# A change to a kernel

A Trainium2 kernel in raw Bass for eight cores. Each change is traced through the code before it is run; then its result is given, and at the end why.

## The inputs

From the reference program:

~~~python
kernel_name = 'mk_seq_postln_d1_jaxref_2048_ff2b0a'
def setup_inputs(seed: int = 0):
    np.random.seed(seed)
    _w = jnp.asarray
    def _L0_attn_setup():
        import jax, jax.numpy as jnp
        import numpy as np
        H = 16
        KVH = 4
        D = 128
        HID = 2048
        EPS = 1e-06
        GROUPS = H // KVH
        def elu_plus_one(x):
            return jax.nn.elu(x) + 1.0
        def _repeat_kv(x, b, s):
            x = x.reshape(b, s, KVH, 1, D)
            x = jnp.broadcast_to(x, (b, s, KVH, GROUPS, D))
            return x.reshape(b, s, H * D)
        def _split_heads(x, b, s, nh):
            return x.reshape(b, s, nh, D).transpose(0, 2, 1, 3)
        key = jax.random.key(seed)
        ks = jax.random.split(key, 8)
        s = 0.02
        return {'hidden_states': jax.random.normal(ks[0], (2, 4096, HID), jnp.float32), 'Wq': jax.random.normal(ks[1], (H * D, HID), jnp.float32) * s, 'bq': jnp.zeros((H * D,), jnp.float32), 'Wk': jax.random.normal(ks[2], (KVH * D, HID), jnp.float32) * s, 'bk': jnp.zeros((KVH * D,), jnp.float32), 'Wv': jax.random.normal(ks[3], (KVH * D, HID), jnp.float32) * s, 'bv': jnp.zeros((KVH * D,), jnp.float32), 'Wo': jax.random.normal(ks[4], (HID, H * D), jnp.float32) * s}
    _L0_attn_in = _L0_attn_setup()
    def _L0_ffn_setup():
        import jax, jax.numpy as jnp
        import numpy as np
        D_MODEL = 2048
        D_FF = 8192
        def absmean_quant(w):
            scale = jnp.mean(jnp.abs(w))
            mask = (jnp.abs(w) >= scale * 0.7).astype(w.dtype)
            return jnp.sign(w) * mask
        key = jax.random.key(seed)
        k_x, k_w1, k_w2 = jax.random.split(key, 3)
        x = jax.random.normal(k_x, (4, 4096, D_MODEL), dtype=jnp.float32)
        w1 = jax.random.normal(k_w1, (D_FF, D_MODEL), dtype=jnp.float32)
        b1 = jnp.zeros((D_FF,), dtype=jnp.float32)
        w2 = jax.random.normal(k_w2, (D_MODEL, D_FF), dtype=jnp.float32)
        b2 = jnp.zeros((D_MODEL,), dtype=jnp.float32)
        return {'x': x, 'w1': w1, 'b1': b1, 'w2': w2, 'b2': b2}
    _L0_ffn_in = _L0_ffn_setup()
    _d = {
        "L0_attn_hidden_states": _L0_attn_in["hidden_states"],
        "L0_attn_Wq": _L0_attn_in["Wq"],
        "L0_attn_bq": _L0_attn_in["bq"],
        "L0_attn_Wk": _L0_attn_in["Wk"],
        "L0_attn_bk": _L0_attn_in["bk"],
        "L0_attn_Wv": _L0_attn_in["Wv"],
        "L0_attn_bv": _L0_attn_in["bv"],
        "L0_attn_Wo": _L0_attn_in["Wo"],
        "L0_ffn_w1": _L0_ffn_in["w1"],
        "L0_ffn_b1": _L0_ffn_in["b1"],
        "L0_ffn_w2": _L0_ffn_in["w2"],
        "L0_ffn_b2": _L0_ffn_in["b2"],
    }
    _x0 = _d["L0_attn_hidden_states"]
    _d["L0_attn_hidden_states"] = jax.random.normal(jax.random.fold_in(jax.random.key(seed), 1), (4, 4096, 2048), dtype=_x0.dtype)
    del _x0
    return _d
~~~

## The kernel

This version passes the check below. Parts that the changes do not touch are left out, as marked.

~~~python
import contextlib
import numpy as np
import concourse.bass as bass
import concourse.mybir as mybir
from concourse.bass_utils import run_bass_kernel_spmd
F32 = mybir.dt.float32
BF16 = mybir.dt.bfloat16
FP8 = mybir.dt.float8e4
AF = mybir.ActivationFunctionType
ALU = mybir.AluOpType
EPS_ATTN = 1e-6
EPS_LN = 1e-5
CBAR = float(np.float32(0.7978845608))
K2048 = CBAR * 2048.0
C24 = float(2.0 ** -24)
C07 = float(np.float32(0.7))
KB = 1024
NSC = 32
NCH = 16
NFC = 64
W_KV0 = 6
NW_KV = 22
NW_Q = 32
NW_WO = 14
NW_ATT = NW_KV + NW_Q
NW_FULL = NW_ATT + NW_WO
NW_HALF = 2 * (128 - NW_FULL)
NW_ALL = NW_FULL + NW_HALF
NW_COL2 = NW_ALL - 64
NU = 64
NU_CL = 4
THR2_QUAD = 58
def w_behind_kv(sc):
    a = sc - W_KV0
    return range(a, a + 1) if 0 <= a < NW_KV else range(0)
def w_behind_q(n):
    return range(NW_KV + n // 2, NW_KV + (n + 1) // 2)
def w_behind_wo(i):
    a = NW_ATT + i // 3
    return range(a, a + 1) if i % 3 == 0 and i < 3 * NW_WO else range(0)
def w_behind_u(u):
    n = THR2_QUAD - 2
    return range(NW_HALF * min(u, n) // n, NW_HALF * min(u + 1, n) // n)
def w_slot(i):
    return i % 2 if i < NW_ATT else (i - NW_ATT) % 3
QORD = [(ic, t) for ic in range(13) for t in range(4)]
QORD += [(ic, t) for t in range(4) for ic in range(13, 16)]
ITEMS = [(0, 0), (0, 1), (1, 0), (1, 1), (0, 2), (0, 3), (1, 2), (1, 3)]
ITEMS += [(c, g) for c in range(2, NCH) for g in range(4)]
LAST = {c: ITEMS.index((c, 3)) for c in range(NCH)}
ENDS = {i: c for c, i in LAST.items()}
WO_BANK = [7, 1, 2, 0]
CL_BANK = [[3, 1, 2, 0], [4, 7, 5, 6], [0, 1, 2, 3], [4, 5, 6, 7]]
F2_BANK = [[4, 5, 6, 7], [0, 1, 2, 3]]
THR1_ITEM = 34
W1_PRE = 4
PRE_ITEM = [48, 52, 56, 60]
W2_PRE = 3
def build_nc():
    nc = bass.Bass("TRN2", target_bir_lowering=False)
    es = contextlib.ExitStack()
    def din(name, shape):
        return nc.dram_tensor(name, shape, F32, kind="ExternalInput").ap()
# ... lines 64 to 70 left out
    w2h = din("w2h", [4, 16, 128, 2048])
# ... lines 72 to 76 left out
    out = nc.dram_tensor("out", [2048, 2048], F32, kind="ExternalOutput").ap()
    x1s = nc.dram_tensor("x1s", [16, 128, 2048], F32, kind="Internal").ap()
    hd = nc.dram_tensor("hd", [2, 2, 128, 64 * 512], BF16, kind="Internal").ap()
    zs = nc.dram_tensor("zs", [16, 128, 2048], F32, kind="Internal").ap()
    w2qd = nc.dram_tensor("w2qd", [4, 128, 64 * 512], FP8, kind="Internal").ap()
    R1 = nc.alloc_sbuf_tensor("R1", [128, 32768], BF16)
    R3 = nc.alloc_sbuf_tensor("R3", [128, 32768], BF16)
    RW = nc.alloc_sbuf_tensor("RW", [128, 16384], BF16)
    MA = nc.alloc_sbuf_tensor("MA", [128, 4096], F32)
    MB = nc.alloc_sbuf_tensor("MB", [128, 4096], F32)
    MC = nc.alloc_sbuf_tensor("MC", [128, 3072], F32)
    r1, r1f = R1.ap(), R1.bitcast(F32).ap()
    r3, r3f, r38 = R3.ap(), R3.bitcast(F32).ap(), R3.bitcast(FP8).ap()
    rw, rwf, rw8 = RW.ap(), RW.bitcast(F32).ap(), RW.bitcast(FP8).ap()
    maf, mab = MA.ap(), MA.bitcast(BF16).ap()
    mbf, mbb, mb8 = MB.ap(), MB.bitcast(BF16).ap(), MB.bitcast(FP8).ap()
    mcf, mcb, mc8 = MC.ap(), MC.bitcast(BF16).ap(), MC.bitcast(FP8).ap()
    ident = nc.alloc_sbuf_tensor("ident", [128, 128], BF16).ap()
    kvsb = nc.alloc_sbuf_tensor("kvsb", [128, 512], BF16).ap()
    ksrep = nc.alloc_sbuf_tensor("ksrep", [128, 512], BF16).ap()
    bq_sb = nc.alloc_sbuf_tensor("bq_sb", [128, 16], F32).ap()
    bq1_sb = nc.alloc_sbuf_tensor("bq1_sb", [128, 16], F32).ap()
    b1_sb = nc.alloc_sbuf_tensor("b1_sb", [128, 64], F32).ap()
    stats = nc.alloc_sbuf_tensor("stats", [128, 8 * 24], F32).ap()
    mv = nc.alloc_sbuf_tensor("mv", [128, 16], F32).ap()
    lnv = nc.alloc_sbuf_tensor("lnv", [128, 8], F32).ap()
    rstd = nc.alloc_sbuf_tensor("rstd", [128, 8], F32).ap()
    thr = nc.alloc_sbuf_tensor("thr", [128, 8], F32).ap()
    c_none = nc.alloc_sbuf_tensor("c_none", [128, 1], F32).ap()
    c_eps_at = nc.alloc_sbuf_tensor("c_eps_at", [128, 1], F32).ap()
    c_eps_ln = nc.alloc_sbuf_tensor("c_eps_ln", [128, 1], F32).ap()
    PBt = [nc.alloc_psum_tensor(f"PB{i}", [128, 512], F32) for i in range(8)]
    PB = [t.ap() for t in PBt]
    PBb = [t.bitcast(BF16).ap() for t in PBt]
    def x_oth(blk, dc):
        return r3[:, blk * 8192 + dc * 512: blk * 8192 + (dc + 1) * 512]
    def x_own(t, dc):
        return r1[:, t * 8192 + dc * 512: t * 8192 + (dc + 1) * 512]
    def x_quarter(blk, q):
        base = r3 if blk < 4 else r1
        o = (blk % 4) * 8192 + q * 2048
        return base[:, o:o + 2048]
    def wk_sb(dc):
        return rw[:, dc * 512:(dc + 1) * 512]
    def wv_sb(dc):
        return rw[:, 8192 + dc * 512: 8192 + (dc + 1) * 512]
    def stage(j):
        return maf[:, j * 2048:(j + 1) * 2048] if j < 2 else mbf[:, 0:2048]
    def wq_sb(ic):
        o = (ic % 3) * 2048
        return mbb[:, o:o + 2048]
    bk1bc, bvbc = mbf[:, 2048:2560], mbf[:, 2560:3072]
    b8t = mb8[:, 8 * KB:10 * KB]
    def kb1(sc):
        return mbf[:, 3072 + (sc % 2) * 512: 3072 + (sc % 2 + 1) * 512]
    def ek(sc):
        return mcf[:, (sc % 2) * 512:(sc % 2 + 1) * 512]
    def sk_sb(sc):
        return mcb[:, 2048 + (sc % 2) * 512: 2048 + (sc % 2 + 1) * 512]
    def sv_sb(sc):
        o = 4096 + (sc % 2) * 516
        return mcb[:, o:o + 516]
    def stage_half(u):
        o = (0, 1024, 3072)[u % 3]
        return mbf[:, o:o + 1024]
# ... lines 142 to 144 left out
    def eq(n):
        return kb1(n)
    def rn(m):
        return ek(m)
    def sq_sb(n):
        return mcb[:, 2048 + (n % 4) * 512: 2048 + (n % 4 + 1) * 512]
    def attn(t, ic):
        return r3[:, t * 8192 + ic * 512: t * 8192 + (ic + 1) * 512]
    def attn_chunk(c, ic):
        o = (c // 4) * 8192 + ic * 512 + (c % 4) * 128
        return r3[:, o:o + 128]
    def x1T_chunk(c, half):
        v = r3.rearrange("p (t dc s) -> p t dc s", t=4, dc=16)
        return v[:, c // 4, half * 8:(half + 1) * 8, (c % 4) * 128:(c % 4 + 1) * 128]
    def wo_sb(ic, g):
        base, o = (rw, 0) if g < 2 else (r1, 0)
        o += ic * 1024 + (g % 2) * 512
        return base[:, o:o + 512]
    def wo_pair(half, pr):
        base, o = (rw, 0) if half == 0 else (r1, 0)
        return base[:, o + pr * 2048: o + (pr + 1) * 2048]
    def yslot(c):
        o = 8192 + (c % 3) * 2048
        return r1f[:, o:o + 2048]
    b2bc = r1f[:, 14336:16384]
    x1bf = mbb[:, 6144:8192]
    def w1q_sb(k):
        return mc8[:, (k % 4) * 2048:(k % 4 + 1) * 2048]
    def zt(i):
        return mcf[:, 2048 + (i % 2) * 512: 2048 + (i % 2 + 1) * 512]
    def w2q_sb(s, g, q):
        if s == 0 and g == 0 and q < W2_PRE:
            return mb8[:, (10 + 2 * q) * KB:(12 + 2 * q) * KB]
        return r38[:, q * 2048:(q + 1) * 2048]
    def w_half_block(fc, hf):
        return w1q_sb(fc)[:, hf * 1024:(hf + 1) * 1024]
    def w_sum(j, i):
        o = (j % 2) * 5120 + i * 1024
        return rw8[:, o:o + 1024]
    def xblk(P, hf, th):
        o = (2 * P + th) * 8192 + hf * 4096
        return r3[:, o:o + 4096]
    def xsum(P, i):
        o = (P * 3 + i) * 4096
        return r1[:, o:o + 4096]
    def tq(u, i):
        o = 2560 + ((u % 2) * 4 + i) * 512
        return rwf[:, o:o + 512]
    def hb(P, half, par):
        base, o = (rw, 13312) if P == 0 else (r1, 30720)
        o += half * 1024 + par * 512
        return base[:, o:o + 512]
    def hb_half(P, half):
        base, o = (rw, 13312) if P == 0 else (r1, 30720)
        return base[:, o + half * 1024: o + (half + 1) * 1024]
    def hid(fc, half):
        if half == 0:
            o = (24576 + fc * 512) if fc < 12 else (fc - 12) * 512 if fc < 60 else 30720 + (fc - 60) * 512
            return r1[:, o:o + 512]
        if fc < 32:
            return rw[:, fc * 512:(fc + 1) * 512]
        return r3[:, 16384 + (fc - 32) * 512: 16384 + (fc - 31) * 512]
    def hid_rows(a, b, half):
        base, o = (r1, (24576 + a * 512) if a < 12 else (a - 12) * 512 if a < 60 else 30720) if half == 0 else (
            (rw, a * 512) if a < 32 else (r3, 16384 + (a - 32) * 512))
        return base[:, o:o + (b - a) * 512]
    def zre(c):
        return stage(c % 3)
    zbuf = stage
    def st(c, g):
        return stats[:, (c % 8) * 24 + g * 6:(c % 8) * 24 + (g + 1) * 6]
    def st_all(c):
        return stats[:, (c % 8) * 24:(c % 8 + 1) * 24]
    def sem(name):
        return es.enter_context(nc.semaphore(name))
    def sems(name, n):
        return [sem(f"{name}{i}") for i in range(n)]
    d_bq, d_b1, d_bk, d_bv, d_b2 = [sem(n) for n in ("d_bq", "d_b1", "d_bk", "d_bv", "d_b2")]
    d_wk, d_wv, d_x0 = sems("d_wk", 4), sems("d_wv", 4), sems("d_x0_", 4)
    d_x = sems("d_x", 8)
    d_st = sems("d_st", 3)
    d_h = sems("d_h", 3)
    d_wq = sems("d_wq", 3)
    d_wo = sems("d_wo", 2)
    d_yi, d_y, d_x1 = sems("d_yi", 3), sems("d_y", 3), sems("d_x1_", 3)
    d_w2s = sems("d_w2s", 2)
    d_hs = sems("d_hs", 4)
    d_ha, d_hb = sems("d_ha", 4), sems("d_hb", 4)
# ... lines 233 to 235 left out
    t_k, t_v, t_kv, t_q, t_n, t_qk, t_wo, t_tr, t_thr, t_cl, t_m, t_w2, t_z = [
        sem(n) for n in ("t_k", "t_v", "t_kv", "t_q", "t_n", "t_qk", "t_wo", "t_tr", "t_thr",
                         "t_cl", "t_m", "t_w2", "t_z")]
    (v_init, v_kb, v_sk, v_sv, v_kvev, v_m, v_sq, v_at, v_y, v_bn, v_ag, v_x1, v_xb, v_thr,
     v_b, v_w1, v_w2, v_z, v_bz, v_ln, v_lt, v_bs, v_q) = [
        sem(n) for n in ("v_init", "v_kb", "v_sk", "v_sv", "v_kvev", "v_m", "v_sq", "v_at", "v_y",
                         "v_bn", "v_ag", "v_x1", "v_xb", "v_thr", "v_b", "v_w1", "v_w2", "v_z",
                         "v_bz", "v_ln", "v_lt", "v_bs", "v_q")]
    a_e, a_abs, a_eq, a_l, a_r, a_x1T, a_ls, a_rs, a_h, a_c, a_ls2, a_rs2 = [
        sem(n) for n in ("a_e", "a_abs", "a_eq", "a_l", "a_r", "a_x1T", "a_ls", "a_rs", "a_h",
                         "a_c", "a_ls2", "a_rs2")]
    p_id, p_b2, p_bs, p_q, p_c = [sem(n) for n in ("p_id", "p_b2", "p_bs", "p_q", "p_c")]
    M1, M4, M5, M6, M7, M2, M3 = range(1, 8)
    def n_m(u, i):
        return 7 * (u - NU_CL) + i
    C1, C4, C5 = 1, 2, 3
    def n_c(u, i):
        return 3 * (u - NU_CL) + i
    VD, VG, VH, VF, VC21, VC12 = range(1, 7)
    def n_q(u, i):
        return 6 * (u - NU_CL) + i
    HF, H21, H12, H22 = range(1, 5)
    def n_h(u, i):
        return 4 * u + i
    def n_hs(j):
        return 16 * (j + 1)
    Q5, Q1, Q6, Q7, Q2 = range(1, 6)
    def n_qs(j, i):
        return 5 * (j - NU_CL // 2) + i
    def n_pc(u):
        return 2 * (u - NU_CL) + 2
    def m_bank(u, i):
        return (n_m(u, i) - 1) % 8
    THR2_BANK = m_bank(THR2_QUAD, M7)
    N_THR = [0, 5, 11]
    N_W = [16 * (1 + sum(w_slot(b) == w_slot(i) for b in range(i))) for i in range(NW_FULL)]
    W_PREV = [max([b for b in range(i) if w_slot(b) == w_slot(i)], default=-1) for i in range(NW_FULL)]
    N_ST = [sum(w_slot(b) == j for b in range(NW_FULL)) for j in range(3)]
    def w_tile(i):
        return w1h[i] if i < 64 else w2h[(i - 64) // 16, (i - 64) % 16]
    def w_half(u):
        return w_tile(NW_FULL + u // 2)[:, (u % 2) * 1024:(u % 2 + 1) * 1024]
    def w1_load_no(k):
        return 16 * (N_ST[k % 2] + k // 2 + 1)
    def w2_load_no(r):
        return 16 * (N_ST[r % 3] + (32 if r % 3 < 2 else 0) + r // 3 + 1)
    def n_zst(i):
        return 16 * (i // 2 + 1)
    def sync_program(e):
# ... lines 285 to 289 left out
        def load_hid(P, half, a, b, signal):
            e.wait_ge(d_hs[2 * P + half], n_hs((b - 1) // 2))
            e.dma_start(out=hid_rows(a, b, half),
                        in_=hd[P, half, :, a * 512:b * 512]).then_inc(signal, 16)
        def load_w(i):
            if W_PREV[i] >= 0:
                e.wait_ge(a_abs, W_PREV[i] + 1)
            e.dma_start(out=stage(w_slot(i)), in_=w_tile(i)).then_inc(d_st[w_slot(i)], 16)
# ... lines 298 to 309 left out
        def load_w1(k):
            if k >= 2:
                e.wait_ge(v_w1, k - 1)
            else:
                e.wait_ge(a_abs, NW_FULL - 1 + k)
            e.dma_start(out=stage(k % 2), in_=w1h[k]).then_inc(d_st[k % 2], 16)
        def load_half(u):
            if u < 2:
                e.wait_ge(a_abs, NW_FULL)
            elif u == 2:
                e.wait_ge(t_tr, 2 * NCH)
            else:
                e.wait_ge(a_abs, NW_FULL + u - 2)
            e.dma_start(out=stage_half(u), in_=w_half(u)).then_inc(d_h[u % 3], 16)
        for k in range(5):
            load_w1(k)
        for h in range(3):
            load_half(h)
        for u in range(NU):
            if 5 + u < NFC and u >= 1:
                load_w1(4 + u)
            for h in w_behind_u(u - 1) if u >= 1 else ():
                if h + 3 < NW_HALF:
                    load_half(h + 3)
            if u == 32:
                load_hid(0, 0, 0, 12, d_ha[0])
        load_w1(NFC - 1)
        def load_w2(r):
            if r < 2:
                e.wait_ge(v_w1, 63 + r)
            elif r == 2:
                e.wait_ge(a_abs, NW_ALL)
            else:
                e.wait_ge(v_w2, r - 2)
            e.dma_start(out=stage(r % 3), in_=w2h[r // 16, r % 16]).then_inc(d_st[r % 3], 16)
        for r in range(3):
            load_w2(r)
        e.wait_ge(t_m, n_m(62, M3))
        load_hid(0, 0, 12, 36, d_ha[1])
        load_w2(3)
        e.wait_ge(t_m, n_m(63, M3))
        load_hid(0, 0, 36, 60, d_ha[2])
        load_w2(4)
        e.wait_ge(d_hs[2], n_hs(31))
        e.wait_ge(d_hs[3], n_hs(31))
        load_hid(0, 0, 60, 64, d_ha[3])
        e.wait_ge(v_q, n_q(63, VC12))
        e.wait_ge(p_c, n_pc(63))
        e.wait_ge(a_h, n_h(63, H22))
        e.wait_ge(d_hs[1], n_hs(31))
        for i in range(4):
            load_w2(5 + i)
            load_hid(0, 1, 16 * i, 16 * i + 16, d_hb[i])
        for r in range(9, 64):
            load_w2(r)
        e.wait_ge(t_z, 28)
        load_hid(1, 0, 0, 12, d_ha[0])
# ... lines 367 to 369 left out
        def reload_w2(g, qt):
            if qt < 3:
                e.wait_ge(t_w2, 15 * (3 + g) + 4 * (qt + 1))
            else:
                e.wait_ge(t_z, 8 * (4 + g))
            e.dma_start(out=r38[:, qt * 8192:(qt + 1) * 8192],
                        in_=w2qd[g, :, qt * 8192:(qt + 1) * 8192]).then_inc(d_w2l[qt], 16)
# ... lines 377 to 387 left out
    def gpsimd_program(e):
# ... lines 389 to 431 left out
        def sum_block(j, i):
            a11, a12 = w_half_block(2 * j, 0), w_half_block(2 * j, 1)
            a21, a22 = w_half_block(2 * j + 1, 0), w_half_block(2 * j + 1, 1)
            if i == Q5:
                e.wait_ge(v_w1, 2 * j + 1)
                if j >= 4:
                    e.wait_ge(t_m, n_m(2 * (j - 2) + 1, M3))
                e.tensor_tensor(w_sum(j, 0), a11, a12, ALU.add, saturate=False).then_inc(p_q)
            else:
                if i == Q1:
                    e.wait_ge(v_w1, 2 * j + 2)
                x, y, op, k = {Q1: (a11, a22, ALU.add, 1), Q6: (a21, a11, ALU.subtract, 2),
                               Q7: (a12, a22, ALU.subtract, 3), Q2: (a21, a22, ALU.add, 4)}[i]
                e.tensor_tensor(w_sum(j, k), x, y, op, saturate=False).then_inc(p_q)
        def last_sums(u):
            e.wait_ge(v_q, n_q(u, VC12))
            e.tensor_tensor(tq(u, 3), tq(u, 3), tq(u, 2), ALU.add).then_inc(p_c)
            e.wait_ge(p_c, n_pc(u) - 1)
            e.tensor_tensor(tq(u, 3), tq(u, 3), tq(u, 1), ALU.subtract).then_inc(p_c)
        for i in (Q5, Q1, Q6, Q7, Q2):
            sum_block(2, i)
        for u in range(NU_CL, NU):
            j, P = u // 2, u % 2
            if u > NU_CL:
                last_sums(u - 1)
            if j + 1 < 32:
                for i in (Q5,) if P == 0 else (Q1, Q6, Q7, Q2):
                    sum_block(j + 1, i)
        last_sums(NU - 1)
        def store_w2(g, q):
            e.wait_ge(v_w2, g * 16 + q + 1)
            e.dma_start(out=w2qd[g, :, q * 2048:(q + 1) * 2048],
                        in_=w2q_sb(0, g, q)).then_inc(d_w2s[g % 2], 16)
        def store_z(s, g, c):
            i = s * 32 + g * 8 + c
            e.wait_ge(v_z, i + 1)
            e.dma_start(out=zs[s * 8 + c, :, g * 512:(g + 1) * 512], in_=zt(i)).then_inc(d_zs[i % 2], 16)
# ... lines 469 to 503 left out
    def tensor_program(e):
        def kv_products(sc):
            e.wait_ge(v_sk, sc + 1)
            e.wait_ge(v_sv, sc + 1)
            for h in range(4):
                ins = e.matmul(PB[4 + h][:, 0:129], sk_sb(sc)[:, h * 128:(h + 1) * 128],
                               sv_sb(sc)[:, h * 129:(h + 1) * 129],
                               start=(sc == 0), stop=(sc == NSC - 1))
            ins.then_inc(t_kv)
# ... lines 513 to 575 left out
        def threshold(no, bank):
            e.wait_ge(v_thr, N_THR[no] + no + 2)
            e.matmul(PB[bank][:, 0:1], ones, thr[:, 6:7], start=True, stop=True).then_inc(t_thr)
# ... lines 579 to 622 left out
        def product(u, i, w, x):
            for dc in range(8):
                ins = e.matmul(PB[m_bank(u, i)], w[:, dc * 128:(dc + 1) * 128], x[:, dc * 512:(dc + 1) * 512],
                               start=(dc == 0), stop=(dc == 7))
            ins.then_inc(t_m)
        for u in range(NU_CL, NU):
            j, P = u // 2, u % 2
            first = u == NU_CL
            if u == THR2_QUAD:
                e.wait_ge(v_q, n_q(u - 1, VH))
                threshold(1, THR2_BANK)
            if P == 0:
                e.wait_ge(p_q, n_qs(j, Q1))
            if u < NU_CL + 2:
                e.wait_ge(v_bs, 2 * P + 2)
            if first:
                e.wait_ge(a_h, 12)
            elif u >= NU_CL + 2:
                e.wait_ge(v_q, n_q(u - 2, VC12))
            product(u, M1, w_sum(j, 1), xsum(P, 0))
            if u < NU_CL + 2:
                e.wait_ge(v_bs, 4 + 2 * P + 2)
            if not first:
                e.wait_ge(a_c, n_c(u - 1, C1))
            product(u, M4, w_half_block(2 * j + 1, 1), xblk(P, 1, 0))
            if not first:
                e.wait_ge(a_c, n_c(u - 1, C4))
            product(u, M5, w_sum(j, 0), xblk(P, 1, 1))
            if P == 0:
                e.wait_ge(p_q, n_qs(j, Q6))
            if u < NU_CL + 2:
                e.wait_ge(p_bs, P + 1)
            if not first:
                e.wait_ge(a_c, n_c(u - 1, C5))
            product(u, M6, w_sum(j, 2), xsum(P, 1))
            if P == 0:
                e.wait_ge(p_q, n_qs(j, Q7))
            if u == THR2_QUAD:
                e.wait_ge(v_thr, N_THR[2])
            if first:
                e.wait_ge(a_h, 16)
            else:
                e.wait_ge(v_q, n_q(u - 1, VH))
            product(u, M7, w_sum(j, 3), xsum(P, 2))
            if P == 0:
                e.wait_ge(p_q, n_qs(j, Q2))
            if not first:
                e.wait_ge(v_q, n_q(u - 1, VF))
            product(u, M2, w_sum(j, 4), xblk(P, 0, 0))
            if not first:
                e.wait_ge(v_q, n_q(u - 1, VC21))
            product(u, M3, w_half_block(2 * j, 0), xblk(P, 0, 1))
        for s in range(2):
            for g in range(4 if s == 0 else 3):
                for P in range(2):
                    p = s * 8 + 2 * g + P
                    for q in range(16):
# ... lines 680 to 688 left out
                        for j in range(4):
                            fc = 4 * q + j
                            for cc in range(4):
                                if fc == 0:
                                    if p >= 2:
                                        e.wait_ge(v_z, 4 * (p - 2) + cc + 1)
                                    elif p == 0:
                                        e.wait_ge(v_q, n_q(62, VC12))
                                        e.wait_ge(a_c, n_c(63, C5))
                                    elif cc == 0:
                                        e.wait_ge(v_q, n_q(63, VC12))
                                ins = e.matmul(PB[F2_BANK[P][cc]], hid(fc, P)[:, cc * 128:(cc + 1) * 128],
                                               w2q_sb(s, g, q)[:, j * 512:(j + 1) * 512],
                                               start=(fc == 0), stop=(fc == 63))
# ... lines 703 to 718 left out
    def vector_program(e):
# ... lines 720 to 750 left out
        def normalise(m):
            e.wait_ge(t_qk, m + 1)
            e.wait_ge(a_r, m + 1)
            e.tensor_tensor(attn(QORD[m][1], QORD[m][0]), PB[3 + m % 2], rn(m), ALU.mult).then_inc(v_at)
        e.wait_ge(v_sv, NSC)
        for n, (ic, t) in enumerate(QORD):
# ... lines 757 to 761 left out
            e.scalar_tensor_tensor(sq_sb(n), PB[n % 3], bq1_sb[:, ic:ic + 1], eq(n),
                                   ALU.add, ALU.max).then_inc(v_sq)
            if n >= 3:
                normalise(n - 3)
        normalise(61)
        def make_threshold(no):
            b = N_THR[no] + no
            if no == 0:
                e.wait_ge(a_abs, 64)
                res = wres[:, 0:64]
                e.tensor_scalar(res, wsum[:, 0:64], -K2048, None, ALU.add).then_inc(v_thr)
            else:
                nf = NW_FULL - 64
                res = wres
                e.wait_ge(a_abs, NW_ALL)
                e.tensor_scalar(res[:, 0:nf], wsum[:, 64:NW_FULL], -K2048, None, ALU.add).then_inc(v_thr)
                e.tensor_scalar(res[:, nf:], wsum[:, NW_FULL:], -K2048 / 2, None, ALU.add).then_inc(v_thr)
            e.wait_ge(v_thr, b + 1)
            e.reduce_sum(thr[:, 6:7], res, mybir.AxisListType.X).then_inc(v_thr)
            e.wait_ge(t_thr, no + 1)
            bank = 4 if no == 0 else THR2_BANK
            e.tensor_scalar(thr[:, 4:5], PB[bank][:, 0:1], C24, CBAR, ALU.mult, ALU.add).then_inc(v_thr)
            e.wait_ge(v_thr, b + 3)
            e.tensor_scalar(thr[:, 2 * no + 1:2 * no + 2], thr[:, 4:5], C07, None, ALU.mult).then_inc(v_thr)
            e.wait_ge(v_thr, b + 4)
            e.tensor_scalar(thr[:, 2 * no:2 * no + 1], thr[:, 2 * no + 1:2 * no + 2], -1.0, None,
                            ALU.mult).then_inc(v_thr)
            e.wait_ge(v_thr, b + 5)
        def ternary(dst, src, no, nb, signal):
            if nb >= 1:
                e.wait_ge(*last_tern[0])
            e.tensor_single_scalar(b8t, src, thr[:, 2 * no:2 * no + 1], ALU.is_le,
                                   saturate=False).then_inc(v_b)
            e.wait_ge(v_b, nb + 1)
            e.scalar_tensor_tensor(dst, src, thr[:, 2 * no + 1:2 * no + 2], b8t,
                                   ALU.is_ge, ALU.subtract, saturate=False).then_inc(signal)
        last_tern = [None]
        def tern_w1(k):
            e.wait_ge(d_st[k % 2], w1_load_no(k))
            if 4 <= k < 8:
                e.wait_ge(t_cl, 8 * (k // 2 - 1))
            elif k >= 8:
                e.wait_ge(t_m, n_m(2 * (k // 2 - 2) + 1, M3))
            ternary(w1q_sb(k), stage(k % 2), 0, k, v_w1)
            last_tern[0] = (v_w1, k + 1)
        def tern_w2(g, q):
            r = g * 16 + q
            e.wait_ge(d_st[r % 3], w2_load_no(r))
            if g >= 1:
                if q == 0:
                    e.wait_ge(d_w2s[(g - 1) % 2], 256 * ((g - 1) // 2 + 1))
                if q < 15:
                    e.wait_ge(t_w2, 15 * (g - 1) + q + 1)
                else:
                    e.wait_ge(t_z, 8 * g)
            elif q == 0:
                e.wait_ge(a_abs, NW_ALL)
            elif q == W2_PRE:
                e.wait_ge(t_m, n_m(62, M3))
            ternary(w2q_sb(0, g, q), stage(r % 3), 1, 64 + r, v_w2)
            last_tern[0] = (v_w2, r + 1)
        def bn_item(j):
            c, g = ITEMS[j]
            e.wait_ge(v_y, j + 1)
            e.bn_stats(st(c, g), yslot(c)[:, g * 512:(g + 1) * 512]).then_inc(v_bn)
            if j in ENDS:
                e.wait_ge(v_bn, j + 1)
                if c >= 2:
                    e.wait_ge(a_rs, c - 1)
                e.bn_aggr(mv[:, 2 * (c % 2):2 * (c % 2) + 2], st_all(c)).then_inc(v_ag)
        def finish_chunk(c):
            e.wait_ge(a_rs, c + 1)
            e.tensor_scalar(yslot(c), yslot(c), mv[:, 2 * (c % 2):2 * (c % 2) + 1],
                            rstd[:, c % 2:c % 2 + 1], ALU.subtract, ALU.mult).then_inc(v_x1)
            e.wait_ge(v_x1, c + 1)
            if c >= 1:
                e.wait_ge(t_tr, 2 * c)
            else:
                e.wait_ge(v_sq, 64)
            e.tensor_copy(x1bf, yslot(c)).then_inc(v_xb)
        for i, (c, g) in enumerate(ITEMS):
# ... lines 843 to 852 left out
                bn_item(i - 1)
            if i - 2 in ENDS:
                finish_chunk(ENDS[i - 2])
            if i == THR1_ITEM - 1:
                make_threshold(0)
            if i in PRE_ITEM:
                tern_w1(PRE_ITEM.index(i))
        bn_item(63)
# ... lines 861 to 871 left out
        for P in range(2):
            e.wait_ge(t_cl, 12 + 4 * P)
            e.wait_ge(p_bs, P + 1)
            e.tensor_tensor(xblk(P, 0, 1), xblk(P, 0, 1), xblk(P, 1, 1), ALU.subtract).then_inc(v_bs)
            e.tensor_tensor(xblk(P, 1, 0), xblk(P, 1, 0), xblk(P, 0, 0), ALU.subtract).then_inc(v_bs)
        def sum_c12(u):
            e.wait_ge(t_m, n_m(u, M3))
            e.tensor_tensor(tq(u, 2), PB[m_bank(u, M3)], tq(u, 2), ALU.add).then_inc(v_q)
        for u in range(NU_CL, NU):
            j, P = u // 2, u % 2
            if u > NU_CL:
                sum_c12(u - 1)
            if u == THR2_QUAD:
                make_threshold(1)
            if j + 1 < 32:
                tern_w1(2 * (j + 1) + P)
            elif u == NU - 1:
                tern_w2(0, 0)
            e.wait_ge(a_c, n_c(u, C5))
            if u >= NU_CL + 2:
                e.wait_ge(a_h, n_h(u - 2, H22))
            e.tensor_tensor(tq(u, 3), tq(u, 1), tq(u, 2), ALU.subtract).then_inc(v_q)
            e.wait_ge(v_q, n_q(u, VD))
            e.tensor_tensor(tq(u, 0), tq(u, 0), tq(u, 3), ALU.add).then_inc(v_q)
            e.wait_ge(t_m, n_m(u, M6))
            e.wait_ge(v_q, n_q(u, VG))
            e.tensor_tensor(tq(u, 3), PB[m_bank(u, M6)], tq(u, 0), ALU.add).then_inc(v_q)
            e.wait_ge(t_m, n_m(u, M7))
            e.wait_ge(v_q, n_q(u, VH))
            e.tensor_tensor(tq(u, 0), PB[m_bank(u, M7)], tq(u, 0), ALU.add).then_inc(v_q)
            e.wait_ge(t_m, n_m(u, M2))
            e.tensor_tensor(tq(u, 1), PB[m_bank(u, M2)], tq(u, 1), ALU.add).then_inc(v_q)
        sum_c12(NU - 1)
        for q in range(1, W2_PRE):
            tern_w2(0, q)
        def evict_z(s, g, c):
            i = s * 32 + g * 8 + c
            e.wait_ge(t_z, i + 1)
            e.wait_ge(d_zt[i % 2], 16 * (i // 2 + 1))
            e.tensor_tensor(zt(i), PB[F2_BANK[c // 4][c % 4]], zt(i), ALU.add).then_inc(v_z)
            e.wait_ge(v_z, i + 1)
            e.bn_stats(st(c, g), zt(i)).then_inc(v_bz)
        def aggregate(s):
            e.wait_ge(v_bz, 32 * (s + 1))
            e.wait_ge(a_rs, NCH)
            for c in range(8):
                e.bn_aggr(mv[:, 2 * c:2 * c + 2], st_all(c)).then_inc(v_lt)
# ... lines 919 to 957 left out
    def scalar_program(e):
        def abs_tile(i):
            j = w_slot(i)
            e.wait_ge(d_st[j], N_W[i])
            e.activation(stage(j), stage(j), AF.Abs, accum_out=wsum[:, i:i + 1]).then_inc(a_abs)
        def abs_half(u):
            e.wait_ge(d_h[u % 3], 16 * (u // 3 + 1))
            i = NW_FULL + u
            e.activation(stage_half(u), stage_half(u), AF.Abs, accum_out=wsum[:, i:i + 1]).then_inc(a_abs)
# ... lines 967 to 974 left out
        def inverse(m):
            e.wait_ge(t_n, m + 1)
            if m >= 2:
                e.wait_ge(v_at, m - 1)
            else:
                e.wait_ge(v_sk, NSC)
            e.activation(rn(m), PB[5 + m % 2], AF.Ln, bias=c_eps_at).then_inc(a_l)
            e.wait_ge(a_l, m + 1)
            e.activation(rn(m), rn(m), AF.Exp, scale=-1.0).then_inc(a_r)
# ... lines 984 to 997 left out
        def chunk_rstd(c):
            e.wait_ge(v_ag, c + 1)
            if c >= 2:
                e.wait_ge(v_x1, c - 1)
            if c >= 1:
                e.wait_ge(a_rs, c)
            e.activation(lnv[:, c % 2:c % 2 + 1], mv[:, 2 * (c % 2) + 1:2 * (c % 2) + 2], AF.Ln,
                         bias=c_eps_ln).then_inc(a_ls)
            e.wait_ge(a_ls, c + 1)
            e.activation(rstd[:, c % 2:c % 2 + 1], lnv[:, c % 2:c % 2 + 1], AF.Exp,
                         scale=-0.5).then_inc(a_rs)
        def evict_x1T(c):
            for half in range(2):
                e.wait_ge(t_tr, 2 * c + half + 1)
                e.activation(x1T_chunk(c, half),
                             PBb[5 + half].rearrange("p (dc s) -> p dc s", dc=8),
                             AF.Copy).then_inc(a_x1T)
# ... lines 1015 to 1022 left out
        def rstd_all():
            e.wait_ge(v_lt, 8)
            e.wait_ge(v_x1, NCH)
            e.activation(lnv, mv.rearrange("p (c two) -> p c two", two=2)[:, :, 1], AF.Ln,
                         bias=c_eps_ln).then_inc(a_ls2)
            e.wait_ge(a_ls2, 1)
            e.activation(rstd, lnv, AF.Exp, scale=-0.5).then_inc(a_rs2)
        def load_x1r(s, g, c):
            i = s * 32 + g * 8 + c
            if i == 0:
                for j in range(3):
                    e.wait_ge(d_x1[j], 16 * (6 if j == 0 else 5))
                e.wait_ge(v_thr, N_THR[2])
            if i >= 2:
                e.wait_ge(d_zs[i % 2], n_zst(i - 2))
                e.wait_ge(v_bz, i - 1)
            e.dma_start(out=zt(i), in_=x1s[s * 8 + c, :, g * 512:(g + 1) * 512]).then_inc(d_zt[i % 2], 16)
        def store_hid(u, half):
            j, P = u // 2, u % 2
            e.wait_ge(a_h, n_h(u, H21 if half == 0 else H22))
            e.dma_start(out=hd[P, half, :, 2 * j * 512:(2 * j + 2) * 512],
                        in_=hb_half(P, half)).then_inc(d_hs[2 * P + half], 16)
        def gelu(u, half, par, src):
            j, P = u // 2, u % 2
            if j == 0 and P == 1:
                e.wait_ge(p_b2, NCH)
            if j >= 1 and par == 0:
                e.wait_ge(d_hs[2 * P + half], n_hs(j - 1))
            e.activation(hb(P, half, par), src, AF.Gelu,
                         bias=b1_sb[:, 2 * j + par:2 * j + par + 1]).then_inc(a_h)
# ... lines 1053 to 1062 left out
                abs_half(h)
        def copy_product(u, i, k, slot):
            e.wait_ge(t_m, n_m(u, i))
            if u >= NU_CL + 2 and k != C1:
                e.wait_ge(p_c, n_pc(u - 2))
            if u >= NU_CL + 2:
                e.wait_ge(a_h, n_h(u - 2, H22))
            e.activation(tq(u, slot), PB[m_bank(u, i)], AF.Copy).then_inc(a_c)
        for u in range(NU_CL, NU):
            halves = list(w_behind_u(u))
# ... lines 1073 to 1080 left out
            copy_product(u, M4, C4, 1)
            copy_product(u, M5, C5, 2)
            if u > NU_CL:
                e.wait_ge(p_c, n_pc(u - 1))
                gelu(u - 1, 1, 1, tq(u - 1, 3))
            for h in halves[1:]:
                abs_half(h)
            if u > NU_CL:
                store_hid(u - 1, 1)
            e.wait_ge(v_q, n_q(u, VF))
            gelu(u, 0, 0, tq(u, 0))
            e.wait_ge(v_q, n_q(u, VC21))
            gelu(u, 0, 1, tq(u, 1))
        store_hid(NU - 1, 0)
        e.wait_ge(v_q, n_q(NU - 1, VC12))
        gelu(NU - 1, 1, 0, tq(NU - 1, 2))
        e.wait_ge(p_c, n_pc(NU - 1))
        gelu(NU - 1, 1, 1, tq(NU - 1, 3))
        store_hid(NU - 1, 1)
        for g in range(4):
            for c in range(8):
# ... lines 1102 to 1136 left out
_NC_CACHE = {}
# ... lines 1138 to 1140 left out
    def f32(a):
        return np.asarray(a, dtype=np.float32)
    def contig(a):
        return np.ascontiguousarray(a)
# ... lines 1145 to 1179 left out
~~~

## The check

Each version is built for the chip and then run in the instruction-level simulator with its race detector on. The run must end, and the outputs must be finite and agree with the reference within bounds. A version can fail by a data race, a semaphore race, a deadlock, NaN or inf, wrong values, a read of memory that it has not written, or a refusal by the build. The simulator fills memory that was never written with NaN and refuses most reads of bytes that still belong to an earlier tile.

## Change 1, to the kernel above

~~~diff
--- before.py
+++ after.py
@@ -19,9 +19,9 @@
 NCH = 16
 NFC = 64
 W_KV0 = 6
-NW_KV = 22
+NW_KV = 26
 NW_Q = 32
-NW_WO = 14
+NW_WO = 16
 NW_ATT = NW_KV + NW_Q
 NW_FULL = NW_ATT + NW_WO
 NW_HALF = 2 * (128 - NW_FULL)
@@ -29,7 +29,7 @@
 NW_COL2 = NW_ALL - 64
 NU = 64
 NU_CL = 4
-THR2_QUAD = 58
+THR2_QUAD = 38
 def w_behind_kv(sc):
     a = sc - W_KV0
     return range(a, a + 1) if 0 <= a < NW_KV else range(0)
@@ -52,10 +52,11 @@
 WO_BANK = [7, 1, 2, 0]
 CL_BANK = [[3, 1, 2, 0], [4, 7, 5, 6], [0, 1, 2, 3], [4, 5, 6, 7]]
 F2_BANK = [[4, 5, 6, 7], [0, 1, 2, 3]]
-THR1_ITEM = 34
+THR1_ITEM = 30
 W1_PRE = 4
 PRE_ITEM = [48, 52, 56, 60]
-W2_PRE = 3
+PRE2_QUAD = [40, 43, 46, 49, 52, 55, 58]
+W2_PRE = 7
 def build_nc():
     nc = bass.Bass("TRN2", target_bir_lowering=False)
     es = contextlib.ExitStack()
@@ -174,7 +175,8 @@
         return mcf[:, 2048 + (i % 2) * 512: 2048 + (i % 2 + 1) * 512]
     def w2q_sb(s, g, q):
         if s == 0 and g == 0 and q < W2_PRE:
-            return mb8[:, (10 + 2 * q) * KB:(12 + 2 * q) * KB]
+            o = 2 * q * KB if q < 4 else (2 + 2 * q) * KB
+            return mb8[:, o:o + 2 * KB]
         return r38[:, q * 2048:(q + 1) * 2048]
     def w_half_block(fc, hf):
         return w1q_sb(fc)[:, hf * 1024:(hf + 1) * 1024]
@@ -224,6 +226,7 @@
     d_x = sems("d_x", 8)
     d_st = sems("d_st", 3)
     d_h = sems("d_h", 3)
+    d_s7, d_mc = sem("d_s7"), sem("d_mc")
     d_wq = sems("d_wq", 3)
     d_wo = sems("d_wo", 2)
     d_yi, d_y, d_x1 = sems("d_yi", 3), sems("d_y", 3), sems("d_x1_", 3)
@@ -244,16 +247,16 @@
     a_e, a_abs, a_eq, a_l, a_r, a_x1T, a_ls, a_rs, a_h, a_c, a_ls2, a_rs2 = [
         sem(n) for n in ("a_e", "a_abs", "a_eq", "a_l", "a_r", "a_x1T", "a_ls", "a_rs", "a_h",
                          "a_c", "a_ls2", "a_rs2")]
-    p_id, p_b2, p_bs, p_q, p_c = [sem(n) for n in ("p_id", "p_b2", "p_bs", "p_q", "p_c")]
+    p_id, p_b2, p_bs, p_q = [sem(n) for n in ("p_id", "p_b2", "p_bs", "p_q")]
     M1, M4, M5, M6, M7, M2, M3 = range(1, 8)
     def n_m(u, i):
         return 7 * (u - NU_CL) + i
     C1, C4, C5 = 1, 2, 3
     def n_c(u, i):
         return 3 * (u - NU_CL) + i
-    VD, VG, VH, VF, VC21, VC12 = range(1, 7)
+    VF1, VF2, VH1, VF, VC21, VH2, VC12, VC22 = range(1, 9)
     def n_q(u, i):
-        return 6 * (u - NU_CL) + i
+        return 8 * (u - NU_CL) + i
     HF, H21, H12, H22 = range(1, 5)
     def n_h(u, i):
         return 4 * u + i
@@ -262,14 +265,13 @@
     Q5, Q1, Q6, Q7, Q2 = range(1, 6)
     def n_qs(j, i):
         return 5 * (j - NU_CL // 2) + i
-    def n_pc(u):
-        return 2 * (u - NU_CL) + 2
     def m_bank(u, i):
         return (n_m(u, i) - 1) % 8
     THR2_BANK = m_bank(THR2_QUAD, M7)
     N_THR = [0, 5, 11]
     N_W = [16 * (1 + sum(w_slot(b) == w_slot(i) for b in range(i))) for i in range(NW_FULL)]
     W_PREV = [max([b for b in range(i) if w_slot(b) == w_slot(i)], default=-1) for i in range(NW_FULL)]
+    W_LAST = [max(b for b in range(NW_FULL) if w_slot(b) == j) for j in range(3)]
     N_ST = [sum(w_slot(b) == j for b in range(NW_FULL)) for j in range(3)]
     def w_tile(i):
         return w1h[i] if i < 64 else w2h[(i - 64) // 16, (i - 64) % 16]
@@ -277,8 +279,19 @@
         return w_tile(NW_FULL + u // 2)[:, (u % 2) * 1024:(u % 2 + 1) * 1024]
     def w1_load_no(k):
         return 16 * (N_ST[k % 2] + k // 2 + 1)
+    w2_slot7 = r1f[:, 12288:14336]
+    def w2_stage(r):
+        if r < W2_PRE:
+            return w2_slot7
+        j = (r - W2_PRE) % 3
+        return maf[:, j * 2048:(j + 1) * 2048] if j < 2 else mcf[:, 0:2048]
+    def w2_signal(r):
+        return d_s7 if r < W2_PRE else (d_st[0], d_st[1], d_mc)[(r - W2_PRE) % 3]
     def w2_load_no(r):
-        return 16 * (N_ST[r % 3] + (32 if r % 3 < 2 else 0) + r // 3 + 1)
+        if r < W2_PRE:
+            return 16 * (r + 1)
+        j = (r - W2_PRE) % 3
+        return 16 * ((N_ST[j] + 32 if j < 2 else 0) + (r - W2_PRE) // 3 + 1)
     def n_zst(i):
         return 16 * (i // 2 + 1)
     def sync_program(e):
@@ -311,7 +324,7 @@
             if k >= 2:
                 e.wait_ge(v_w1, k - 1)
             else:
-                e.wait_ge(a_abs, NW_FULL - 1 + k)
+                e.wait_ge(a_abs, W_LAST[k] + 1)
             e.dma_start(out=stage(k % 2), in_=w1h[k]).then_inc(d_st[k % 2], 16)
         def load_half(u):
             if u < 2:
@@ -325,42 +338,45 @@
             load_w1(k)
         for h in range(3):
             load_half(h)
+        def load_w2(r):
+            if r == 0:
+                e.wait_ge(d_x1[2], 16 * 5)
+            elif r < W2_PRE or r >= W2_PRE + 3:
+                e.wait_ge(v_w2, r if r < W2_PRE else r - 2)
+            elif r < W2_PRE + 2:
+                e.wait_ge(v_w1, 63 + r - W2_PRE)
+            else:
+                e.wait_ge(t_m, n_m(63, M3))
+                e.wait_ge(p_q, n_qs(31, Q2))
+            e.dma_start(out=w2_stage(r), in_=w2h[r // 16, r % 16]).then_inc(w2_signal(r), 16)
         for u in range(NU):
             if 5 + u < NFC and u >= 1:
                 load_w1(4 + u)
             for h in w_behind_u(u - 1) if u >= 1 else ():
                 if h + 3 < NW_HALF:
                     load_half(h + 3)
-            if u == 32:
-                load_hid(0, 0, 0, 12, d_ha[0])
+            if u in PRE2_QUAD:
+                load_w2(PRE2_QUAD.index(u))
         load_w1(NFC - 1)
-        def load_w2(r):
-            if r < 2:
-                e.wait_ge(v_w1, 63 + r)
-            elif r == 2:
-                e.wait_ge(a_abs, NW_ALL)
-            else:
-                e.wait_ge(v_w2, r - 2)
-            e.dma_start(out=stage(r % 3), in_=w2h[r // 16, r % 16]).then_inc(d_st[r % 3], 16)
-        for r in range(3):
-            load_w2(r)
+        load_w2(W2_PRE)
+        load_w2(W2_PRE + 1)
+        e.wait_ge(v_w2, W2_PRE)
+        load_hid(0, 0, 0, 12, d_ha[0])
         e.wait_ge(t_m, n_m(62, M3))
         load_hid(0, 0, 12, 36, d_ha[1])
-        load_w2(3)
         e.wait_ge(t_m, n_m(63, M3))
+        load_w2(W2_PRE + 2)
         load_hid(0, 0, 36, 60, d_ha[2])
-        load_w2(4)
         e.wait_ge(d_hs[2], n_hs(31))
         e.wait_ge(d_hs[3], n_hs(31))
         load_hid(0, 0, 60, 64, d_ha[3])
-        e.wait_ge(v_q, n_q(63, VC12))
-        e.wait_ge(p_c, n_pc(63))
+        e.wait_ge(v_q, n_q(63, VC22))
         e.wait_ge(a_h, n_h(63, H22))
         e.wait_ge(d_hs[1], n_hs(31))
         for i in range(4):
-            load_w2(5 + i)
+            load_w2(W2_PRE + 3 + i)
             load_hid(0, 1, 16 * i, 16 * i + 16, d_hb[i])
-        for r in range(9, 64):
+        for r in range(W2_PRE + 7, 64):
             load_w2(r)
         e.wait_ge(t_z, 28)
         load_hid(1, 0, 0, 12, d_ha[0])
@@ -443,21 +459,13 @@
                 x, y, op, k = {Q1: (a11, a22, ALU.add, 1), Q6: (a21, a11, ALU.subtract, 2),
                                Q7: (a12, a22, ALU.subtract, 3), Q2: (a21, a22, ALU.add, 4)}[i]
                 e.tensor_tensor(w_sum(j, k), x, y, op, saturate=False).then_inc(p_q)
-        def last_sums(u):
-            e.wait_ge(v_q, n_q(u, VC12))
-            e.tensor_tensor(tq(u, 3), tq(u, 3), tq(u, 2), ALU.add).then_inc(p_c)
-            e.wait_ge(p_c, n_pc(u) - 1)
-            e.tensor_tensor(tq(u, 3), tq(u, 3), tq(u, 1), ALU.subtract).then_inc(p_c)
         for i in (Q5, Q1, Q6, Q7, Q2):
             sum_block(2, i)
         for u in range(NU_CL, NU):
             j, P = u // 2, u % 2
-            if u > NU_CL:
-                last_sums(u - 1)
             if j + 1 < 32:
                 for i in (Q5,) if P == 0 else (Q1, Q6, Q7, Q2):
                     sum_block(j + 1, i)
-        last_sums(NU - 1)
         def store_w2(g, q):
             e.wait_ge(v_w2, g * 16 + q + 1)
             e.dma_start(out=w2qd[g, :, q * 2048:(q + 1) * 2048],
@@ -629,7 +637,7 @@
             j, P = u // 2, u % 2
             first = u == NU_CL
             if u == THR2_QUAD:
-                e.wait_ge(v_q, n_q(u - 1, VH))
+                e.wait_ge(v_q, n_q(u - 1, VH1))
                 threshold(1, THR2_BANK)
             if P == 0:
                 e.wait_ge(p_q, n_qs(j, Q1))
@@ -638,12 +646,13 @@
             if first:
                 e.wait_ge(a_h, 12)
             elif u >= NU_CL + 2:
-                e.wait_ge(v_q, n_q(u - 2, VC12))
+                e.wait_ge(v_q, n_q(u - 2, VC22))
             product(u, M1, w_sum(j, 1), xsum(P, 0))
             if u < NU_CL + 2:
                 e.wait_ge(v_bs, 4 + 2 * P + 2)
             if not first:
                 e.wait_ge(a_c, n_c(u - 1, C1))
+                e.wait_ge(v_q, n_q(u - 1, VF2))
             product(u, M4, w_half_block(2 * j + 1, 1), xblk(P, 1, 0))
             if not first:
                 e.wait_ge(a_c, n_c(u - 1, C4))
@@ -654,6 +663,7 @@
                 e.wait_ge(p_bs, P + 1)
             if not first:
                 e.wait_ge(a_c, n_c(u - 1, C5))
+                e.wait_ge(v_q, n_q(u - 1, VF1))
             product(u, M6, w_sum(j, 2), xsum(P, 1))
             if P == 0:
                 e.wait_ge(p_q, n_qs(j, Q7))
@@ -662,7 +672,7 @@
             if first:
                 e.wait_ge(a_h, 16)
             else:
-                e.wait_ge(v_q, n_q(u - 1, VH))
+                e.wait_ge(v_q, n_q(u - 1, VH1))
             product(u, M7, w_sum(j, 3), xsum(P, 2))
             if P == 0:
                 e.wait_ge(p_q, n_qs(j, Q2))
@@ -670,7 +680,7 @@
                 e.wait_ge(v_q, n_q(u - 1, VF))
             product(u, M2, w_sum(j, 4), xblk(P, 0, 0))
             if not first:
-                e.wait_ge(v_q, n_q(u - 1, VC21))
+                e.wait_ge(v_q, n_q(u - 1, VH2))
             product(u, M3, w_half_block(2 * j, 0), xblk(P, 0, 1))
         for s in range(2):
             for g in range(4 if s == 0 else 3):
@@ -693,10 +703,10 @@
                                     if p >= 2:
                                         e.wait_ge(v_z, 4 * (p - 2) + cc + 1)
                                     elif p == 0:
-                                        e.wait_ge(v_q, n_q(62, VC12))
                                         e.wait_ge(a_c, n_c(63, C5))
+                                        e.wait_ge(v_q, n_q(63, VF2) if cc else n_q(62, VC22))
                                     elif cc == 0:
-                                        e.wait_ge(v_q, n_q(63, VC12))
+                                        e.wait_ge(v_q, n_q(63, VC22))
                                 ins = e.matmul(PB[F2_BANK[P][cc]], hid(fc, P)[:, cc * 128:(cc + 1) * 128],
                                                w2q_sb(s, g, q)[:, j * 512:(j + 1) * 512],
                                                start=(fc == 0), stop=(fc == 63))
@@ -764,7 +774,7 @@
             if n >= 3:
                 normalise(n - 3)
         normalise(61)
-        def make_threshold(no):
+        def begin_threshold(no):
             b = N_THR[no] + no
             if no == 0:
                 e.wait_ge(a_abs, 64)
@@ -778,6 +788,8 @@
                 e.tensor_scalar(res[:, nf:], wsum[:, NW_FULL:], -K2048 / 2, None, ALU.add).then_inc(v_thr)
             e.wait_ge(v_thr, b + 1)
             e.reduce_sum(thr[:, 6:7], res, mybir.AxisListType.X).then_inc(v_thr)
+        def finish_threshold(no):
+            b = N_THR[no] + no
             e.wait_ge(t_thr, no + 1)
             bank = 4 if no == 0 else THR2_BANK
             e.tensor_scalar(thr[:, 4:5], PB[bank][:, 0:1], C24, CBAR, ALU.mult, ALU.add).then_inc(v_thr)
@@ -796,17 +808,19 @@
             e.scalar_tensor_tensor(dst, src, thr[:, 2 * no + 1:2 * no + 2], b8t,
                                    ALU.is_ge, ALU.subtract, saturate=False).then_inc(signal)
         last_tern = [None]
+        n_tern = [0]
         def tern_w1(k):
             e.wait_ge(d_st[k % 2], w1_load_no(k))
             if 4 <= k < 8:
                 e.wait_ge(t_cl, 8 * (k // 2 - 1))
             elif k >= 8:
                 e.wait_ge(t_m, n_m(2 * (k // 2 - 2) + 1, M3))
-            ternary(w1q_sb(k), stage(k % 2), 0, k, v_w1)
+            ternary(w1q_sb(k), stage(k % 2), 0, n_tern[0], v_w1)
             last_tern[0] = (v_w1, k + 1)
+            n_tern[0] += 1
         def tern_w2(g, q):
             r = g * 16 + q
-            e.wait_ge(d_st[r % 3], w2_load_no(r))
+            e.wait_ge(w2_signal(r), w2_load_no(r))
             if g >= 1:
                 if q == 0:
                     e.wait_ge(d_w2s[(g - 1) % 2], 256 * ((g - 1) // 2 + 1))
@@ -818,8 +832,9 @@
                 e.wait_ge(a_abs, NW_ALL)
             elif q == W2_PRE:
                 e.wait_ge(t_m, n_m(62, M3))
-            ternary(w2q_sb(0, g, q), stage(r % 3), 1, 64 + r, v_w2)
+            ternary(w2q_sb(0, g, q), w2_stage(r), 1, n_tern[0], v_w2)
             last_tern[0] = (v_w2, r + 1)
+            n_tern[0] += 1
         def bn_item(j):
             c, g = ITEMS[j]
             e.wait_ge(v_y, j + 1)
@@ -853,8 +868,10 @@
                 bn_item(i - 1)
             if i - 2 in ENDS:
                 finish_chunk(ENDS[i - 2])
-            if i == THR1_ITEM - 1:
-                make_threshold(0)
+            if i == THR1_ITEM - 2:
+                begin_threshold(0)
+            if i == THR1_ITEM + 1:
+                finish_threshold(0)
             if i in PRE_ITEM:
                 tern_w1(PRE_ITEM.index(i))
         bn_item(63)
@@ -874,34 +891,39 @@
             e.wait_ge(p_bs, P + 1)
             e.tensor_tensor(xblk(P, 0, 1), xblk(P, 0, 1), xblk(P, 1, 1), ALU.subtract).then_inc(v_bs)
             e.tensor_tensor(xblk(P, 1, 0), xblk(P, 1, 0), xblk(P, 0, 0), ALU.subtract).then_inc(v_bs)
-        def sum_c12(u):
+        def sum_m3(u):
             e.wait_ge(t_m, n_m(u, M3))
             e.tensor_tensor(tq(u, 2), PB[m_bank(u, M3)], tq(u, 2), ALU.add).then_inc(v_q)
+            e.wait_ge(v_q, n_q(u, VH2))
+            e.tensor_tensor(tq(u, 0), PB[m_bank(u, M3)], tq(u, 0), ALU.add).then_inc(v_q)
         for u in range(NU_CL, NU):
             j, P = u // 2, u % 2
             if u > NU_CL:
-                sum_c12(u - 1)
+                sum_m3(u - 1)
             if u == THR2_QUAD:
-                make_threshold(1)
+                finish_threshold(1)
             if j + 1 < 32:
                 tern_w1(2 * (j + 1) + P)
-            elif u == NU - 1:
-                tern_w2(0, 0)
             e.wait_ge(a_c, n_c(u, C5))
             if u >= NU_CL + 2:
                 e.wait_ge(a_h, n_h(u - 2, H22))
-            e.tensor_tensor(tq(u, 3), tq(u, 1), tq(u, 2), ALU.subtract).then_inc(v_q)
-            e.wait_ge(v_q, n_q(u, VD))
-            e.tensor_tensor(tq(u, 0), tq(u, 0), tq(u, 3), ALU.add).then_inc(v_q)
+            e.tensor_tensor(tq(u, 3), tq(u, 1), PB[m_bank(u, M5)], ALU.subtract).then_inc(v_q)
+            e.wait_ge(v_q, n_q(u, VF1))
+            e.tensor_tensor(tq(u, 3), PB[m_bank(u, M1)], tq(u, 3), ALU.add).then_inc(v_q)
             e.wait_ge(t_m, n_m(u, M6))
-            e.wait_ge(v_q, n_q(u, VG))
-            e.tensor_tensor(tq(u, 3), PB[m_bank(u, M6)], tq(u, 0), ALU.add).then_inc(v_q)
+            e.tensor_tensor(tq(u, 0), PB[m_bank(u, M6)], tq(u, 0), ALU.add).then_inc(v_q)
             e.wait_ge(t_m, n_m(u, M7))
-            e.wait_ge(v_q, n_q(u, VH))
-            e.tensor_tensor(tq(u, 0), PB[m_bank(u, M7)], tq(u, 0), ALU.add).then_inc(v_q)
+            e.wait_ge(v_q, n_q(u, VF2))
+            e.tensor_tensor(tq(u, 3), PB[m_bank(u, M7)], tq(u, 3), ALU.add).then_inc(v_q)
             e.wait_ge(t_m, n_m(u, M2))
             e.tensor_tensor(tq(u, 1), PB[m_bank(u, M2)], tq(u, 1), ALU.add).then_inc(v_q)
-        sum_c12(NU - 1)
+            e.wait_ge(v_q, n_q(u, VH1))
+            e.tensor_tensor(tq(u, 0), tq(u, 0), PB[m_bank(u, M2)], ALU.subtract).then_inc(v_q)
+            if u == THR2_QUAD - 1:
+                begin_threshold(1)
+            if u in PRE2_QUAD:
+                tern_w2(0, PRE2_QUAD.index(u))
+        sum_m3(NU - 1)
         for q in range(1, W2_PRE):
             tern_w2(0, q)
         def evict_z(s, g, c):
@@ -1063,8 +1085,6 @@
                 abs_half(h)
         def copy_product(u, i, k, slot):
             e.wait_ge(t_m, n_m(u, i))
-            if u >= NU_CL + 2 and k != C1:
-                e.wait_ge(p_c, n_pc(u - 2))
             if u >= NU_CL + 2:
                 e.wait_ge(a_h, n_h(u - 2, H22))
             e.activation(tq(u, slot), PB[m_bank(u, i)], AF.Copy).then_inc(a_c)
@@ -1081,21 +1101,21 @@
             copy_product(u, M4, C4, 1)
             copy_product(u, M5, C5, 2)
             if u > NU_CL:
-                e.wait_ge(p_c, n_pc(u - 1))
-                gelu(u - 1, 1, 1, tq(u - 1, 3))
+                e.wait_ge(v_q, n_q(u - 1, VC22))
+                gelu(u - 1, 1, 1, tq(u - 1, 0))
             for h in halves[1:]:
                 abs_half(h)
             if u > NU_CL:
                 store_hid(u - 1, 1)
             e.wait_ge(v_q, n_q(u, VF))
-            gelu(u, 0, 0, tq(u, 0))
+            gelu(u, 0, 0, tq(u, 3))
             e.wait_ge(v_q, n_q(u, VC21))
             gelu(u, 0, 1, tq(u, 1))
         store_hid(NU - 1, 0)
         e.wait_ge(v_q, n_q(NU - 1, VC12))
         gelu(NU - 1, 1, 0, tq(NU - 1, 2))
-        e.wait_ge(p_c, n_pc(NU - 1))
-        gelu(NU - 1, 1, 1, tq(NU - 1, 3))
+        e.wait_ge(v_q, n_q(NU - 1, VC22))
+        gelu(NU - 1, 1, 1, tq(NU - 1, 0))
         store_hid(NU - 1, 1)
         for g in range(4):
             for c in range(8):
~~~

### Trace

1. Hunks in order.
- Constants: NW_KV 26, NW_WO 16, THR2_QUAD 38, THR1_ITEM 30, new PRE2_QUAD (7 entries), W2_PRE 7.
- `w2q_sb`: the early tiles spread over MB.
- Semaphores: `d_s7`, `d_mc` added, `p_c` and `n_pc` removed, `n_q` with eight steps per quad.
- `W_LAST`, `w2_slot7`, `w2_stage`, `w2_signal`, `w2_load_no`.
- Sync: `load_w1` wait, `load_w2` rewritten and partly moved into the quad loop, `load_hid(0, 0, 0, 12)` moved.
- GpSimd: `last_sums` removed.
- Tensor: waits on VH1, VF1, VF2, VH2, VC22.
- Vector: threshold split in two, `n_tern` counter, `sum_m3`, new combination formulas, `tern_w2` inside the loop.
- Scalar: `p_c` waits removed, Gelu sources changed.

2. Do the counts fit? NW_ATT = 58, NW_FULL = 74, NW_HALF = 108, NW_ALL = 182, which is less than the former 188, so `wsum` shrinks. Slots 0 and 1 take 29 tiles each before 58. The next 16 go 6, 5, 5, so N_ST = 35, 34, 5. W_LAST is 73, 71, 72, so `load_w1(0)` waits a_abs 74 and `load_w1(1)` waits 72. Each is the last abs on its slot. The kv range sc 6..31 gives 26 tiles, and wo i = 0, 3, ..., 45 gives 16. These agree.

3. Second threshold. `w_behind_u` now has n = 36, so the last half is handled at u = 35. `begin_threshold(1)` at u = 37 waits a_abs 182, which is reachable. Threshold 0 leaves v_thr at 5. The two `tensor_scalar` additions give 7, the reduction gives 8, and the tensor side waits 5 + 1 + 2 = 8. `finish_threshold(1)` takes it to 11, which the M7 product of quad 38 waits for. THR2_BANK = (7·34 + 5 − 1) % 8 = 2. Its former user is M6 of quad 37, index (7·33 + 4 − 1) % 8 = 2, and VH1 of 37 is awaited first. This path neither hangs nor collides.

4. Is the new algebra right? tq3 = M4 − M5, plus M1, plus M7, giving C11. tq0 = M1 + M6, minus M2, plus M3, giving C22. tq1 = M4 + M2 and tq2 = M5 + M3. Gelu reads tq3, tq1, tq2, tq0 in that order. Increment order is VF1 1, VF2 2, VH1 3, VF 4, VC21 5, VH2 6, VC12 7, VC22 8, matching `n_q`. Each Vector instruction has at most one PSUM tensor, so the two-PSUM rule in the Trainium skill's PSUM page is kept.

5. PSUM reuse: a product takes the bank of the product eight back. M4 follows M1 (C1, VF2), M5 follows M4 (C4), M6 follows M5 (C5, VF1), M7 follows M6 (VH1), M2 follows M7 (VF), and M3 follows M2 (VH2, the last reader). M1 follows M3 of u − 2 (VC22). The Vector reads of M5 and M1 come after a_c C5, so ScalarE's copies are finished. All eight-back pairs are covered.

6. Early tile memory. `w2_slot7` is r1f 12288:14336, that is r1 24576:28672, the same bytes as `yslot(2)`. Its stores for c = 2, 5, 8, 11, 14 are five, awaited as `d_x1[2]` 80. The `w2q_sb` bytes are 0 to 8 KB, then 10 to 16 KB of MB, around `b8t` at 8 to 10 KB. The a_abs 182 wait in `tern_w2(0, 0)` covers the half-tile stages. The bytes do not overlap one another.

7. How often does each early tile get made? The loop has `if u in PRE2_QUAD: tern_w2(0, PRE2_QUAD.index(u))`, which runs q = 0..6 at u = 40, 43, 46, 49, 52, 55, 58. After it, v_w2 is 7. The diff's context then keeps, behind `sum_m3(NU - 1)`, the lines `for q in range(1, W2_PRE): tern_w2(0, q)`. With W2_PRE = 7 this runs q = 1..6 again. In the old code only q = 0 was inside the loop, so the trailing loop was needed; now it is a repetition.

8. What do the repeats wait for? For q = 1: `w2_signal(1)` is `d_s7` at 32, long met because it stands at 112. `last_tern` is (v_w2, 7), or (v_w2, q) in the later repeats, also met. The q == 0 and q == W2_PRE branches are not taken. `n_tern` moves along, so v_b waits remain consistent and no hang results. The source of all six is the single slot `w2_slot7`, whose last loaded contents were tile 6.

9. Who else writes that slot? Sync has `e.wait_ge(v_w2, W2_PRE)` followed by `load_hid(0, 0, 0, 12, d_ha[0])`. `hid_rows(0, 12, 0)` is r1[24576:30720], which contains all of r1 24576:28672. The wait for 7 is met after quad 58's ternary. The other waits are v_w1 63 and 64 and `d_hs[0]`, all reachable before quad 63 ends. The repeated Vector reads wait on nothing from `d_ha[0]`, and the DMA does not wait for them. So a DMA write and six pairs of Vector reads of the same bytes are unordered.

10. Destinations too. GpSimd's `store_w2(g, q)` waits v_w2 ≥ g·16 + q + 1, so for q = 1 it needs 2, met already from the first pass. It reads `w2q_sb(0, 0, 1)` through DMA while the repeat rewrites those bytes. The call of `store_w2` is in lines left out, but the printed wait would not order it.

11. Counter side. The repeats raise v_w2 from 7 to 13. `load_w2(10)` waits v_w2 ≥ 8 and writes maf slot 0, which tile 7 occupies. That value is now reached by the first repeat, before tile 7's ternary reads it. This is a further unordered overwrite. Within the repeats, the wait (v_w2, 2) no longer guards `b8t` against the preceding reader either.

12. Would something else come first? The kv, threshold and quad phases were closed in steps 2 to 5. `load_w2(1)` at u = 43 needs v_w2 1 from quad 40, and `load_w1(47)` precedes it, so the sync queue does not cycle. Values would also be wrong, because w2 tiles 1 to 5 would be replaced by a ternary of tile 6 or of hidden data. The race detector meets the unordered accesses during the run, before outputs are compared.

13. Forecast: failure by data race. The slot at r1 24576:28672 is rewritten by the hidden reload with no order against the repeated `tern_w2(0, 1..6)` reads, and early v_w2 counts add more overlaps. Wrong values are the second-ranked outcome.

Verdict before the run: it fails with a data race (chance of passing: 3 in 100).

### Result

The version failed with a data race.

~~~text
RaceCondition: Single-core race (core 0)
READ(R1) without proper synchronization with prior op WRITE(R1) that updates d_ha0 to 16, but this READ only waited on d_ha0 >= 0. The prior op is SDMA packets on HWDGE queue of SP (qSPDynamicHW) engines 0,1,2,3,4,5,6,7,8,9,10,11,12,13,14,15 (#263 on engine 0).
Prior Instruction I-566 :  SP DMACopy out=[dt.bfloat16@R1_set+24576:[[32768, 128], [1, 6144]]] in=[dt.bfloat16@hd_set:[[32768, 128], [1, 6144]]] queue=qSPDynamicHW mode=Copy oob_is_err=True cce_op=AluOpType.bypass single_packet=False ant_dge_precooked=True  update:S[d_ha0]+=16
Current Instruction I-4268 : DVE TensorScalarPtr out=[dt.float8e4@MB_set+8192:[[16384, 128], [1, 2048]]] in=[dt.float32@R1_set+12288:[[16384, 128], [1, 2048]], dt.float32@thr_set+2:[[8, 128], [1, 1]]] op0=AluOpType.is_le reverse0=False op1=AluOpType.bypass reverse1=False apply_transpose=False is_tensor_scalar_addr=False is_scalar_tensor_tensor=False is_tensor_tensor_scan=False negate_second_output=False  update:S[v_b]++1
~~~

## Trying a fix

Steps 7 to 9 found it. I-4268 is the `is_le` of the repeated `tern_w2(0, 1)`: it writes `b8t` at `MB_set+8192` and reads `w2_slot7` at `R1_set+12288`, against I-566, the reload signalling `d_ha0`. The loop at `PRE2_QUAD` already makes all seven tiles, so the trailing loop must go.

~~~diff
--- before.py
+++ after.py
@@ -925,6 +925,4 @@
                 tern_w2(0, PRE2_QUAD.index(u))
         sum_m3(NU - 1)
-        for q in range(1, W2_PRE):
-            tern_w2(0, q)
         def evict_z(s, g, c):
             i = s * 32 + g * 8 + c
~~~

Each early tile is then made once, and `v_w2` is 7 when the reload may start, after the last read of the slot. `load_w2(10)` waits for 8, which only tile 7 now supplies, and `n_tern` reaches 71 there. The remaining risk is a second fault in the tail: the left-out calls likely start at `W2_PRE`, and the wider MB tiles may meet a later load of `stage(2)`. The counts that can be checked agree, so a pass is likelier. Chance of passing: 85 in 100.

The patched version passed the check.

The run confirms that with the six repeats gone the check passes; the patched version was not run on a chip. The message names no q, so that I-4268 belongs to `tern_w2(0, 1)` is inferred from the order of the calls. The forecast's start of the remaining calls at `W2_PRE` rests on left-out lines, as its "likely" says. The patch cures the fault and gives up no overlap and no part of the change.

## Why change 1 failed

The deciding rule is from the code and the message: a reader after the DMA must be ordered after the DMA's completion, or the DMA after every reader. The Trainium skill's DMA page says that only the full completion increment shows that data has landed. Before the change only q = 0 ran inside the quads, and each tile of the tail loop had its own staged load in `stage(r % 3)`, outside R1. A chip would be harmed as well: the repeats rewrite tiles 1 to 6 from tile 6's bytes or hidden data (not run).

The trace in hindsight. The forecast was right. Steps 7 and 9 decided it. Step 8 is false in "`last_tern` is (v_w2, 7)": `tern_w1` runs on through k = 63 at u = 61, so the first repeat waits for (v_w1, 64), also already met. The failing run settles the `d_ha[0]` overlap only. The early release of `load_w2(10)` at v_w2 8 in step 11 follows from the printed code but is not in the message; the patched version lacks it, since the repeats are gone. Step 10 rested on a `store_w2` call in left-out lines, as it said; the repeated rewrite is gone too.

To carry over. When work is moved from a tail loop into a main loop and its bound constant grows, check that the tail loop no longer repeats it, and list which semaphore counts and slot reuses the repeated calls would disturb.
